# A change to a kernel

A Trainium2 kernel in Tile. Each change is traced through the code before it is run; then its result is given, and at the end why.

## The inputs

From the reference program:

~~~python
kernel_name = 'mk_adj_resnorm_d1_adj_64_67bb22'
def setup_inputs(seed: int = 0):
    np.random.seed(seed)
    _w = jnp.asarray
    def _rec_inputs():
        import jax
        import jax.numpy as jnp
        _gk = jax.random.key(seed)
        x = -0.000929 + 1 * jax.random.normal(jax.random.fold_in(_gk, 1), (8, 2048, 64), jnp.float32)
        _w = (1.0 + jnp.arange(2048, dtype=jnp.float32)) ** -0.5
        _w = _w / _w.mean()
        _pij = jnp.clip(0.00390625 * _w[:, None] * _w[None, :], 0.0, 1.0)
        _a = jax.random.uniform(jax.random.fold_in(_gk, 2), (2048, 2048)) < _pij
        adj = _a.astype(jnp.int32)
        return x, adj
    x, adj = _rec_inputs()
    def _L0_gnn_setup():
        import jax, jax.numpy as jnp
        import numpy as np
        NEG = -1e+16
        LN_EPS = 1e-05
        def _gat_layer(h, mask, b):
            scores = jnp.einsum('...nd,...md->...nm', h, h)
            scores = jnp.where(mask, scores, NEG)
            attn = jax.nn.softmax(scores, axis=-1)
            return jnp.einsum('...nm,...md->...nd', attn, h) + b
        key = jax.random.key(seed)
        ks = jax.random.split(key, 6)
        B, N, C, H, D = (8, 2048, 64, 4, 64)
        x = jax.random.normal(ks[0], (B, N, C), dtype=jnp.float32)
        graph = jax.random.randint(ks[1], (N, N), 0, 2, dtype=jnp.int32)
        bnd_h = float(np.sqrt(6.0 / (C + D)))
        Wh = jax.random.uniform(ks[2], (H, D, C), jnp.float32, -bnd_h, bnd_h)
        bh = jnp.zeros((H, D), jnp.float32)
        bnd_o = float(np.sqrt(6.0 / (H * D + D)))
        Wo = jax.random.uniform(ks[3], (D, H * D), jnp.float32, -bnd_o, bnd_o)
        bo = jnp.zeros((D,), jnp.float32)
        gamma = jnp.ones((D,), jnp.float32)
        beta = jnp.zeros((D,), jnp.float32)
        return {'x': x, 'graph': graph, 'Wh': Wh, 'bh': bh, 'Wo': Wo, 'bo': bo, 'gamma': gamma, 'beta': beta}
    _L0_gnn_all = _L0_gnn_setup()
    _L0_gnn_in = {k: v for k, v in _L0_gnn_all.items() if k in ('Wh', 'bh', 'Wo', 'bo', 'gamma', 'beta', )}
    del _L0_gnn_all
    return {
        "x": x,
        "adj": adj,
        "L0_gnn_Wh": _L0_gnn_in["Wh"],
        "L0_gnn_bh": _L0_gnn_in["bh"],
        "L0_gnn_Wo": _L0_gnn_in["Wo"],
        "L0_gnn_bo": _L0_gnn_in["bo"],
        "L0_gnn_gamma": _L0_gnn_in["gamma"],
        "L0_gnn_beta": _L0_gnn_in["beta"],
    }
~~~

## The kernel

This version passes the check below. Parts that the changes do not touch are left out, as marked.

~~~python
from contextlib import ExitStack
import math
import concourse.bass as bass
import concourse.tile as tile
from concourse import mybir
from concourse.masks import make_identity
from concourse._compat import with_exitstack
F32 = mybir.dt.float32
I32 = mybir.dt.int32
BF16 = mybir.dt.bfloat16
U8 = mybir.dt.uint8
U16 = mybir.dt.uint16
AF = mybir.ActivationFunctionType
OP = mybir.AluOpType
# ... lines 15 to 19 left out
HUB = 56
SET = 12
# ... lines 22 to 26 left out
def general_kernel(ctx: ExitStack, tc: tile.TileContext, x, adj, Wh, bh, Wo, bo, gamma, beta, out):
    nc = tc.nc
    B, N, C = x.shape
    H, D, _ = Wh.shape
    P = 128
    NB = N // P
    GI = 2
    GR = GI * P
    NG = NB // GI
    HP = H // 2
    HALF = N // 2
    const = ctx.enter_context(tc.tile_pool(name="const", bufs=1))
    big = ctx.enter_context(tc.tile_pool(name="big", bufs=1))
    epool = ctx.enter_context(tc.tile_pool(name="epool", bufs=4 * GI))
    work = ctx.enter_context(tc.tile_pool(name="work", bufs=1))
    small = ctx.enter_context(tc.tile_pool(name="small", bufs=8))
    psum = ctx.enter_context(tc.tile_pool(name="psum", bufs=2, space=bass.MemoryType.PSUM))
# ... lines 44 to 46 left out
        return psum.tile([P, 512], F32, tag="t", name=name)
    turn = [0]
# ... lines 49 to 54 left out
    ident = const.tile([P, P], F32, name="ident")
# ... lines 56 to 102 left out
    bias = {}
    def load_mask(r):
# ... lines 105 to 108 left out
        bias[r] = const.tile([P, N], BF16, name=f"bias{r}")
        nc.gpsimd.tensor_scalar(bias[r], st, 0.0, NEG, OP.is_le, OP.mult)
    class Unit:
# ... lines 112 to 115 left out
        def prepare(self):
# ... lines 117 to 121 left out
            n, rows = self.n, slice(self.b2 * C, (self.b2 + 1) * C)
            w = whT[rows, self.hp * P:(self.hp + 1) * P]
            xt = xT[self.bp]
# ... lines 125 to 139 left out
        def scores(self, g, step):
            n = self.n
            i, half = divmod(step, 2)
# ... lines 143 to 149 left out
            ps = [psum.tile([P, HALF], F32, tag="s", name=f"s{n}_{g}_{step}_{j}") for j in range(2)]
            for c in range(HALF // 512):
                for j in range(2):
                    rows = slice(j * D, (j + 1) * D)
                    c0 = half * HALF + c * 512
# ... lines 155 to 205 left out
        def project(self, g, z):
            p = bank(f"pp{self.n}_{g}")
            w = woT[:, self.hp, :]
            rows = slice(self.b2 * D, (self.b2 + 1) * D)
            nc.tensor.matmul(p[rows, :GR], w, z, start=True, stop=True)
# ... lines 211 to 213 left out
            hT = h2T[rows, g * GR:(g + 1) * GR]
            hN = h2N[:, g * GI:(g + 1) * GI, 2 * self.b2, :]
            pn = p[:, GR:GR + GI * D].rearrange("p (i d) -> p i d", i=GI)
            if self.hp == 0:
                nc.vector.tensor_copy(hT, p[rows, :GR])
                nc.vector.tensor_copy(hN, pn)
            else:
                nc.vector.tensor_add(hT, hT, p[rows, :GR])
                nc.vector.tensor_add(hN, hN, pn)
        def finish(self, g, z):
            n, K = self.n, 2 * GI
            p = bank(f"pf{n}_{g}")
            for i in range(GI):
                nc.tensor.transpose(p[:, i * P:(i + 1) * P], z[:, i * P:(i + 1) * P], ident)
                r = (g * GI + i) * P
                nc.tensor.transpose(p[:, GR + i * P:GR + (i + 1) * P], xT[self.bp][:, r:r + P], ident)
            rows = p.rearrange("p (s k d) -> p s k d", s=2, d=D)
            y = work.tile([P, K, D], F32, tag="y", name=f"y{n}_{g}", bufs=2)
            def norm(src, tag):
                st = small.tile([P, 4, K], F32, tag="st", name=f"st{n}_{g}_{tag}", bufs=2)
                sq = work.tile([P, K, D], F32, tag="rz", name=f"sq{n}_{g}_{tag}")
                nc.vector.tensor_reduce(st[:, 0, :], src, AX.X, OP.add)
                nc.vector.tensor_scalar(st[:, 0, :], st[:, 0, :], 1.0 / D, None, OP.mult)
                nc.vector.tensor_tensor(y, src, st[:, 0, :].unsqueeze(2).to_broadcast([P, K, D]), OP.subtract)
                nc.vector.tensor_mul(sq, y, y)
                nc.vector.tensor_reduce(st[:, 1, :], sq, AX.X, OP.add)
                nc.vector.tensor_scalar(st[:, 2, :], st[:, 1, :], 1.0 / D, EPS, OP.mult, OP.add)
                nc.gpsimd.tensor_tensor(st[:, 3, :], st[:, 2, :], mhalf, OP.pow)
                nc.vector.tensor_mul(y, y, st[:, 3, :].unsqueeze(2).to_broadcast([P, K, D]))
            norm(rows[:, 0], 0)
            nc.vector.tensor_mul(y, y, gam.unsqueeze(1).to_broadcast([P, K, D]))
            nc.vector.tensor_add(y, y, bet.unsqueeze(1).to_broadcast([P, K, D]))
            nc.vector.tensor_add(y, y, rows[:, 1])
# ... lines 247 to 258 left out
    todo = [(u, g) for u in units for g in range(NG)]
# ... lines 260 to 262 left out
    for k, (u, g) in enumerate(todo):
# ... lines 264 to 275 left out
        if u.second and u.bp + 1 < B // 2:
            if g == NG - 5:
                xst = load_x(u.bp + 1)
            if g == NG - 3:
# ... lines 280 to 290 left out
def fast_kernel(ctx: ExitStack, tc: tile.TileContext, x, adj, Wh, bh, Wo, bo, gamma, beta, out, flag):
    nc = tc.nc
    B, N, C = x.shape
    H, D, _ = Wh.shape
    P = 128
    NB = N // P
    Q = B // 2
    HP = H // 2
    K1 = D + 1
    PW = 2 * K1
    ROW = Q * PW
    PO = 2 * (D + 1)
    NS = (N - HUB) // SET
    NG = NS // 2
    M = SET * H
    GM = 2 * Q * SET
    SEG, KEEP = 8, 32
    FIRST = 60
    NR = (NS + FIRST - 1) // FIRST
    S10 = 10
    HALFN = N // 2
    assert NS * SET == N - HUB and NG * 2 == NS and HUB % 4 == 0 and NS % 2 == 0
    const = ctx.enter_context(tc.tile_pool(name="const", bufs=1))
    dram = ctx.enter_context(tc.tile_pool(name="scratch", bufs=1, space=bass.MemoryType.DRAM))
    stage = ExitStack()
    early = stage.enter_context(tc.tile_pool(name="early", bufs=1))
    rowp = stage.enter_context(tc.tile_pool(name="rowp", bufs=11))
    work = stage.enter_context(tc.tile_pool(name="work", bufs=2))
    begin = ExitStack()
# ... lines 320 to 325 stand in the diff
        return rowp.tile([P, Q, PW], F32, tag="rows", name=name)
    def sums(p):
        return slice(p * K1, (p + 1) * K1)
    ident = const.tile([P, P], F32, name="ident")
    make_identity(nc, ident)
    identb = const.tile([P, P], BF16, name="identb")
    nc.vector.tensor_copy(identb, ident)
    wnat = early.tile([P, H, C], F32, name="wnat")
    whT = early.tile([P, H * D], F32, name="whT")
    gram = early.tile([P, H, P], F32, name="gram")
    wos = early.tile([D, H * D], F32, name="wos")
    woT = early.tile([P, HP, D], F32, name="woT")
    bhp = early.tile([P, HP], F32, name="bhp")
    bob = early.tile([P, 2, D], F32, name="bob")
    gam = const.tile([P, D], F32, name="gam")
    bet = const.tile([P, D], F32, name="bet")
    table1 = dram.tile([N, ROW], F32, name="table1")
    table2 = dram.tile([N, ROW], F32, name="table2")
    NV = (NS + 7) // 8
# ... lines 345 to 355 stand in the diff
    over = const.tile([P, 12], F32, name="over")
    shifts = const.tile([P, 3], F32, name="shifts")
    ones = const.tile([P, 1], F32, name="ones")
    bits = const.tile([P, SET], I32, name="bits")
    xrow = {}
    def load_x(i):
        t = xrow[i] = rows_tile(f"x{i}")
        nc.vector.memset(t[:, :, 0:PW:PW - 1], 1.0)
        for p in range(2):
            nc.scalar.dma_start(out=t[:, :, 1 + p * D:1 + (p + 1) * D],
                                in_=x[p::2, i * P:(i + 1) * P, :].rearrange("q n c -> n q c"))
    def save_x(i):
        nc.sync.dma_start(out=table1[i * P:(i + 1) * P, :], in_=xrow[i].rearrange("n q c -> n (q c)"))
    NCH = HALFN
    in_round = [min(FIRST, NS - FIRST * r) for r in range(NR)]
    pieces = [(r, t, m) for r in range(NR) for t in range((in_round[r] + S10 - 1) // S10) for m in range(2)]
    load_x(0)
    hubraw = [early.tile([HUB, NCH], I32, tag="raw", name=f"hubraw{k}", bufs=3) for k in range(2)]
    for k in range(2):
        nc.sync.dma_start(out=hubraw[k], in_=adj[0:HUB, k * NCH:(k + 1) * NCH])
    for r in range(2):
        nc.sync.dma_start(out=wnat[half(r)], in_=Wh.rearrange("h d c -> d h c"))
# ... lines 378 to 385 left out
    nc.gpsimd.memset(shifts[:, 0:1], -SHIFT1)
    nc.gpsimd.memset(shifts[:, 1:2], -SHIFT2)
    nc.gpsimd.memset(gram, 0.0)
    powers = early.tile([120, P], BF16, name="powers")
    nc.gpsimd.memset(powers, 0.0)
    d = powers[:, :126].rearrange("p (g c) -> p g c", g=3)[:, :, :10]
    for k in range(SET):
        nc.gpsimd.affine_select(out=d, in_=d, pattern=[[0, 3], [-1, 10]], base=-10 * k, channel_multiplier=1,
                                compare_op=OP.not_equal, fill=float(1 << k))
    number = early.tile([P, 2, HALFN], U16, name="number")
# ... lines 396 to 398 left out
    def weights():
        pw = two("pw")
        for h in range(H):
            for r in range(2):
                w = wnat[half(r), h, :]
                nc.tensor.matmul(pw[half(r), r, h * D:(h + 1) * D], w, w, start=True, stop=True)
                nc.tensor.matmul(pw[half(r), r, (H + h) * D:(H + h + 1) * D], w, ident[half(r), half(r)],
                                 start=True, stop=True)
        for r in range(2):
            nc.vector.tensor_copy(gram[half(r), :, half(r)], pw[half(r), r, :H * D].rearrange("c (h e) -> c h e", h=H))
            nc.scalar.copy(whT[half(r), :], pw[half(r), r, H * D:])
        po = two("po")
        for hp in range(HP):
            nc.tensor.matmul(po[:, 0, hp * D:(hp + 1) * D], wos[:, hp * P:(hp + 1) * P], ident[:D, :D], start=True, stop=True)
        nc.vector.tensor_copy(woT.rearrange("p q d -> p (q d)"), po[:, 0, :HP * D])
    def turn(tp, rows):
        for q in range(Q):
            nc.tensor.transpose(tp[:, q * P:(q + 1) * P], rows[:, q, 1:1 + P], ident)
    def leaky(cat, n, name):
        z = work.tile([P, HP, 2, n], F32, tag="z", name=name, bufs=3)
        for hp in range(HP):
            nc.scalar.activation(z[:, hp], cat[:, :, hp * n:(hp + 1) * n], AF.Identity, bias=bhp[:, hp:hp + 1], scale=1.0)
        return z
    def leak(z):
        f = z.rearrange("p q s n -> p (q s n)")
        nc.vector.scalar_tensor_tensor(f, f, SLOPE, f, OP.mult, OP.max)
    def project(ot, cat, n):
        for hp in range(HP):
            for s in range(2):
                for j in range(2):
# ... lines 429 to 449 stand in the diff
        for t in range(2):
            for h in range(H):
                nc.tensor.matmul(py[:, t, h * 2 * HUB:(h + 1) * 2 * HUB], gram[:, h, :],
                                 xT[:, 2 * t:2 * t + 2, :HUB], start=True, stop=True)
            nc.vector.tensor_copy(yh[:, t, :].rearrange("p (n h) -> p n h", h=H),
                                  py[:, t, :H * 2 * HUB].rearrange("p (h n) -> p n h", h=H))
    def turn_x(i):
        tp = two(f"px{i}")
        turn(tp[:, 0, :], xrow[i])
        nc.scalar.copy(xT[:, :, i * P:(i + 1) * P], tp[:, 0, :].rearrange("c (q n) -> c q n", q=Q))
    def hub_scores(i, t):
        sp = two(f"sh{i}_{t}")
        for k in range(2):
            for p in range(2):
                for r in range(2):
                    nc.tensor.matmul(sp[half(r), p, k * HW:(k + 1) * HW],
                                     xT[half(p), 2 * t + k, i * P + r * 64:i * P + (r + 1) * 64],
                                     yh[half(p), t, k * HW:(k + 1) * HW], start=True, stop=True)
        e = es[t][:, :4 * HW]
        nc.vector.tensor_tensor(e.rearrange("p (a k n) -> p a k n", a=2, k=2),
                                sp[:, :, :2 * HW].rearrange("p a (k n) -> p a k n", k=2),
                                maskh[:, i, :].unsqueeze(1).unsqueeze(1).to_broadcast([P, 2, 2, HW]), OP.subtract)
        nc.scalar.activation(e, e, AF.Exp, bias=shifts[:, 0:1], scale=1.0)
    hubo = [two(f"oh{t}", "o") for t in range(2)]
    def hub_values(i, t):
        for v in range(2):
            for k in range(2):
                for p in range(2):
                    for u in range(2):
                        c0 = (2 * p + k) * HW + (2 * v + u) * HV
                        nc.tensor.matmul(hubo[t][half(u), v, k * PO + p * K1:k * PO + (p + 1) * K1], es[t][:, c0:c0 + 64],
                                         xrow[i][:, 2 * t + k, sums(p)], start=(i == 0 and k == 0 and p == 0),
                                         stop=(i == NB - 1), skip_group_check=True)
    def hub_end(t):
        op = hubo[t][:, :, :2 * PO].rearrange("a v (k c) -> a v k c", k=2)
        r = rall[:, NG + t, :].rearrange("a (v k p) -> a v k p", v=2, k=2)
        osb = keys[0][:, t * 512:(t + 1) * 512].rearrange("p (v k c) -> p v k c", v=2, k=2)
        nc.vector.reciprocal(r, op[:, :, :, 0:PO:PO - 1])
        nc.vector.tensor_tensor(osb.rearrange("a v k (p c) -> a v k p c", p=2),
                                op[:, :, :, 1:1 + 2 * D].rearrange("a v k (p c) -> a v k p c", p=2),
                                r.unsqueeze(4).to_broadcast([P, 2, 2, 2, D]), OP.mult)
        hub_osb[t] = osb
    def hub_later(t, new):
        n = 2 * HUB
        osb = hub_osb[t]
        def turn_back():
            pt = new(f"oth{t}", "T")
            for v in range(2):
                for k in range(2):
                    nc.tensor.transpose(pt[:, 0, (2 * v + k) * P:(2 * v + k + 1) * P], osb[:, v, k, :], ident)
            ot = held["oth", t] = work.tile([P, H, n], F32, tag="ot", name=f"otbh{t}")
            nc.scalar.copy(ot.rearrange("c h (w n) -> c h w n", w=8),
                           pt[:, 0, :].rearrange("c (w n) -> c w n", w=8)[:, :, :HV].rearrange("c w (n h) -> c h w n", h=H))
        def through_heads():
            cat = new(f"cath{t}", "C")
            project(held.pop(("oth", t)), cat, n)
            z = held["zh", t] = leaky(cat, n, f"zh{t}")
            leak(z)
        def to_table():
            z = held.pop(("zh", t))
            ph = new(f"hh{t}", "S")
            for p in range(2):
                for hp in range(HP):
                    v = z[:, hp, p, :].rearrange("d (v k m) -> d k v m", v=2, k=2)
                    nc.tensor.matmul(ph[half(p), 0, :n], woT[:, hp, :], v, start=(hp == 0), stop=(hp == HP - 1))
            nc.vector.tensor_copy(ownh[:, t, :], ph[:, 0, :n])
            nc.tensor.transpose(ph[:n, 1, :P], ownh[:, t, :], ident)
            r = rowts[t]
            nc.vector.tensor_tensor(r[:n, 1:1 + P], ph[:n, 1, :P], bob[:n].rearrange("n p d -> n (p d)"), OP.add)
            dst = table2[:HUB, :].rearrange("n (q c) -> q n c", q=Q)
            for k in range(2):
                nc.sync.dma_start(out=dst[2 * t + k], in_=r[k * HUB:(k + 1) * HUB])
        return [turn_back, through_heads, to_table]
    hub_osb = {}
    keys = [early.tile([P, HALFN], F32, name=f"keys{k}") for k in range(2)]
    cand = early.tile([P, SEG * KEEP], F32, name="cand")
    best = early.tile([P, P], F32, name="best")
    ahead = {}
    byset = adj[HUB:, :].rearrange("(k s) m -> k s m", s=NS)
    def load_adj(r, t, m):
        s0 = FIRST * r + S10 * t
        ns = min(S10, NS - s0)
        np_ = ns * SET
        raw = early.tile([120, NCH], I32, tag="raw", name=f"raw{r}_{t}_{m}", bufs=3)
        nc.sync.dma_start(out=raw[:np_], in_=byset[:, s0:s0 + ns, m * NCH:(m + 1) * NCH])
        if m == 0:
            ahead[r, t] = early.tile([120, 2, HALFN + 80], BF16, tag="a", name=f"a{r}_{t}", bufs=5)
        a = ahead[r, t]
        w = NCH // 2
        nc.gpsimd.tensor_scalar(a[:np_, :, m * w:(m + 1) * w], raw[:np_].rearrange("p (c h) -> p h c", h=2),
                                1.0, 0.0, OP.min, OP.max)
        if m == 1:
            c0 = (HUB + s0) // 2
            for h in range(2):
                d = a[:np_, h, c0:c0 + NS // 2 * SET].rearrange("p (k c) -> p k c", k=SET)[:, :, :ns // 2]
                nc.gpsimd.affine_select(out=d, in_=d, pattern=[[-ns, SET], [-2, ns // 2]], base=-h,
                                        channel_multiplier=1, compare_op=OP.not_equal, fill=1.0)
    def powers_of(ns, g):
        return powers[:ns * SET, g * 32:(g + 1) * 32] if ns == S10 else powers6[:ns * SET, g, :]
    last = NS % S10
    powers6 = early.tile([120, 3, 32], BF16, name="powers6")
    if last:
        nc.gpsimd.memset(powers6, 0.0)
    def make_powers6():
        g = in_round[NR - 1] // S10 % 3
        d = powers6[:last * SET, g, 10 * g:10 * g + last]
        for k in range(SET):
# ... lines 557 to 576 left out
    def pick(r):
# ... lines 578 to 582 left out
        def top(src, dst, last):
            def job():
                nc.vector.max(out=dst, in_=src)
                if not last:
                    nc.vector.match_replace(out=src, in_to_replace=dst, in_values=src, imm_value=-1.0)
# ... lines 588 to 602 left out
        def slots():
            nc.vector.tensor_copy(over[:, 2 * r + 1:2 * r + 2], best[:, P - 1:P])
            pb = two(f"pb{r}") if r == 0 else late_two(f"pb{r}")
            nc.tensor.transpose(pb[:, 0, :P], best, ident)
            for c, a, n in runs:
                nc.vector.tensor_copy(keysi[:, a:a + n], pb[:, 0, c:c + n])
            nc.vector.tensor_scalar(index[:, s0:s0 + n_r], keysi[:, s0:s0 + n_r], N - 1, None, OP.bitwise_and)
        todo.append(slots)
        def members(a, b):
            def job():
                w = b - a
                t = work.tile([P, 14, SET], I32, tag="member", name=f"member{a}")
                nc.vector.tensor_tensor(t[:, :w], keysi[:, a:b].unsqueeze(2).to_broadcast([P, w, SET]),
                                        bits.unsqueeze(1).to_broadcast([P, w, SET]), OP.bitwise_and)
                nc.vector.tensor_scalar(mask[:, a:b, :].rearrange("p s (k h) -> p (s k) h", h=H),
                                        t[:, :w].rearrange("p s k -> p (s k)").unsqueeze(2).to_broadcast([P, w * SET, H]),
                                        0.0, 255.0, OP.is_equal, OP.mult)
# ... lines 620 to 623 left out
    rows = {}
    held = {}
    def gather(table, s, layer, new):
        t = rows[layer, s] = new(f"g{layer}_{s}")
        nc.gpsimd.indirect_dma_start(out=t.rearrange("n q c -> n (q c)"), out_offset=None, in_=table,
                                     in_offset=bass.IndirectOffsetOnAxis(ap=index[:, s:s + 1], axis=0))
    def own_rows(m):
        w = min(4, NS - 4 * m)
        t = held["x", m] = work.tile([P, 2 * GM], F32, tag="xo", name=f"xo{m}", bufs=2)
        src = xT[:, :, HUB:].rearrange("c q (k s) -> c s q k", s=NS)[:, 4 * m:4 * m + w]
        nc.gpsimd.tensor_copy(t[:, :w * 48].rearrange("c (s q k) -> c s q k", s=w, q=Q), src)
    def columns(g, cat):
        n = min(4, NS - 4 * (g // 2)) * 48
        for k in range(2):
            nc.tensor.matmul(cat[:, k, 2 * GM:2 * GM + n], gram[:, g % 2 * 2 + k, :], held["x", g // 2][:, :n], start=True, stop=True)
    def keep_columns(g, cat):
        n = min(4, NS - 4 * (g // 2)) * 48
        if g % 2 == 0:
            held["y", g // 2] = work.tile([P, 2 * GM, H], F32, tag="yg", name=f"y{g // 2}", bufs=2)
        nc.scalar.copy(held["y", g // 2][:, :n, g % 2 * 2:g % 2 * 2 + 2], cat[:, :, 2 * GM:2 * GM + n].rearrange("p a n -> p n a"))
    def scores(g, sp):
        xt = held.pop(("T", 1, g)).rearrange("c j (q n) -> c j q n", q=Q)
        y = held["y", g // 2][:, g % 2 * GM:(g % 2 + 1) * GM, :].rearrange("p n h -> p (n h)")
        for j in range(2):
            for q in range(Q):
                for p in range(2):
                    for r in range(2):
                        nc.tensor.matmul(sp[half(r), p, (q * 2 + j) * M:(q * 2 + j + 1) * M], xt[half(p), j, q, half(r)],
                                         y[half(p), (j * Q + q) * M:(j * Q + q + 1) * M], start=True, stop=True)
    def weigh(g, sp):
        e = es[g % 2]
        nc.vector.tensor_tensor(e[:, :16 * M].rearrange("p (a q n) -> p a q n", a=2, q=Q),
                                sp[:, :, :8 * M].rearrange("p a (q n) -> p a q n", q=Q),
                                mask[:, 2 * g:2 * g + 2, :].rearrange("p s n -> p (s n)").unsqueeze(1).unsqueeze(1)
                                .to_broadcast([P, 2, Q, 2 * M]), OP.subtract)
    def lift(g):
        e = es[g % 2]
        nc.scalar.activation(e[:, :16 * M], e[:, :16 * M], AF.Exp, bias=shifts[:, 0:1], scale=1.0)
    OQ = 256
    def values(g, op):
        e = es[g % 2]
        for j in range(2):
            rw = rows.pop((1, 2 * g + j))
            for q in range(Q):
                for p in range(2):
                    c0 = (p * 8 + q * 2 + j) * M
                    o0 = q // 2 * OQ + q % 2 * (D + 2) + p
                    nc.tensor.matmul(op[half(p), j, o0:o0 + K1], e[:, c0:c0 + 64], rw[:, q, sums(p)], start=True, stop=True)
    def invert(g, op):
        v = op.rearrange("a j (k c) -> a (j k) c", k=2)[:, :, :2 * (D + 2)].rearrange("a w (s c) -> a w s c", s=2)
        osb = held["o", g] = work.tile([P, 4, 2, D], F32, tag="osb", name=f"osb{g}")
        r = rall[:, g, :].rearrange("a (w s) -> a w s", w=4)
        for p in range(2):
            nc.vector.reciprocal(r[half(p)], v[half(p), :, :, p * K1])
        nc.vector.tensor_tensor(osb, v[:, :, :, 1:K1], r.unsqueeze(3).to_broadcast([P, 4, 2, D]), OP.mult)
    def turned(op):
        return op.rearrange("a j (k c) -> a (j k) c", k=2)[:, :, 2 * (D + 2):2 * (D + 2) + 112]
    def turn_values(g, op):
        osb = held.pop(("o", g))
        for w in range(4):
            nc.tensor.transpose(turned(op)[:, w, :], osb[:112, w].rearrange("a s c -> a (s c)"), ident[:112, :112])
    def keep_values(g, op):
        ot = held["ot", g] = work.tile([P, H, GM], F32, tag="ot", name=f"otb{g}")
        v = turned(op)
        for p in range(2):
            nc.scalar.copy(ot.rearrange("c h (p w n) -> c p h w n", p=2, w=4)[:, p],
                           v[:, :, p * 64:p * 64 + M].rearrange("c w (n h) -> c h w n", h=H))
    def second_maps(g, ph):
        z = held.pop(("z", g))
        for hp in range(HP):
            for p in range(2):
                src = z[:, hp, :, p * 48:(p + 1) * 48].rearrange("k s (w n) -> k s w n", w=4)
# ... lines 696 to 702 stand in the diff
        dst = table2[HUB:, :].rearrange("(n s) (q c) -> s q n c", s=NS, q=Q)
        for j in range(2):
            nc.sync.dma_start(out=dst[2 * g + j], in_=r[j * 48:(j + 1) * 48])
    todo = {}
    def more(n):
        for _ in range(n):
            if pieces:
# ... lines 710 to 715 stand in the diff
    picks = []
    def some(n):
        for _ in range(n):
            if picks:
                picks.pop(0)()
    for e in es:
        nc.vector.memset(e[:, 4 * HW:], 1.0)
    pend = None
    for i in range(NB):
        if i + 4 < NB:
            load_x(i + 4)
        more(2 if i < 7 else 1)
        save_x(i)
        if i == 2:
            nc.gpsimd.memset(rall[:, NG:, :], 1.0)
            nc.gpsimd.memset(rall2, 1.0)
            nc.gpsimd.memset(over, 0.0)
            for k in range(SET):
                nc.gpsimd.memset(bits[:, k:k + 1], N << k)
            nc.gpsimd.memset(shifts[:, 2:3], EPS)
# ... lines 736 to 740 left out
        for t in range(2):
            hub_scores(i, t)
            if t == 0 and i + 1 < NB:
# ... lines 744 to 747 left out
            if t == 1 and i in (3, 6):
                make_keys(0, (i - 3) // 3, two)
                if i == 6:
                    picks = pick(0)
            if t == 1 and i in (9, 15):
                make_keys(1, (i - 9) // 6, two)
            some(3)
    hub_values(*pend)
    while picks:
        picks.pop(0)()
# ... lines 758 to 763 left out
    spot = const.tile([P, 2], F32, name="spot")
# ... lines 765 to 775 left out
    def late_two(name):
        return one(name, "T")
# ... lines 778 to 781 left out
    for i in range(-3, NG + 3):
        sp = one(f"s{i}", "S")
        if 0 <= i - 3 < NG:
            second_rows(i - 3, sp[:GM, 1, 384:512])
        if 0 <= i - 2 < NG:
            second_maps(i - 2, sp[:, 0, 384:384 + GM])
        if 0 <= i + 1 < NG:
            scores(i + 1, sp)
            weigh(i + 1, sp)
        if 0 <= i < NG:
            turn_values(i, op)
            keep_values(i, op)
        if 0 <= i + LOOK < NG and i > -3:
            if i >= 0:
                after(held["ot", i][0:1, H - 1, GM - 1:GM])
            gather(table1, 2 * (i + LOOK), 1, rows_tile)
        if 0 <= i + 1 < NG:
            lift(i + 1)
        if 0 <= i + LOOK < NG and i > -3:
            if i >= 0:
                after(es[(i + 1) % 2][0:1, 16 * M - 1:16 * M])
            gather(table1, 2 * (i + LOOK) + 1, 1, rows_tile)
        if i + 5 < NG and i % 2 and i >= -1:
            own_rows((i + 5) // 2)
        if 0 <= i + 3 < NG:
            tp = one(f"t{i + 3}", "T")
            for j in range(2):
                turn(tp[:, j, :], rows[1, 2 * (i + 3) + j])
        if i < NG:
            cat = one(f"cat{i}", "C")
        if 0 <= i + 3 < NG + NG % 2:
            columns(i + 3, cat)
        if 0 <= i < NG:
            project(held.pop(("ot", i)), cat, GM)
        if 0 <= i + 1 < NG:
# ... lines 817 to 825 stand in the diff
            t = held["T", 1, i + 3] = work.tile([P, 2, 512], F32, tag="xTg", name=f"xTg{i + 3}", bufs=3)
            nc.scalar.copy(t, tp)
        if 0 <= i < NG:
            held["z", i] = leaky(cat, GM, f"z{i}")
        if 0 <= i + 3 < NG + NG % 2:
            keep_columns(i + 3, cat)
        if i >= 0:
            some(1)
        if 0 <= i + 1 < NG:
            invert(i + 1, op)
        if i >= 0:
            if slow:
                slow.pop(0)()
            more(1)
            some(1 if i < 22 or i % 2 else 0)
            if todo3 and i == todo3[0][0]:
                make_keys(2, todo3.pop(0)[1], late_two)
            if not picks:
                ready = done
            if not picks and not todo3 and done < NS:
                picks = pick(2)
                done = NS
            assert i + 1 + LOOK >= NG or 2 * (i + 1 + LOOK) + 1 < ready
    assert not picks and not pieces and not todo3 and done == NS
    begin.close()
    stage.close()
    late = ctx.enter_context(tc.tile_pool(name="late", bufs=2))
    psum2 = ctx.enter_context(tc.tile_pool(name="psum2", bufs=1, space=bass.MemoryType.PSUM))
    def bank2(name, tag, bufs=1):
        return psum2.tile([P, 2, 512], F32, tag=tag, name=name, bufs=bufs)
    def rows2(name):
        return late.tile([P, Q, PW], F32, tag="rows", name=name, bufs=24)
    bd = [late.tile([P, 4, Q, 32], F32, name=f"bd{k}", bufs=1) for k in range(3)]
    for t in bd:
        nc.gpsimd.memset(t, 0.0)
    es2 = [late.tile([P, 2 * Q, 4, 32], F32, name=f"es2_{k}", bufs=1) for k in range(2)]
    esh = [late.tile([P, 912], F32, name=f"esh{k}", bufs=1) for k in range(2)]
    xrs = [late.tile([P, 8, D], F32, name=f"xr{k}", bufs=1) for k in range(5)]
    for k in range(2):
        nc.vector.memset(es2[k], 0.0)
        nc.vector.memset(esh[k][:, 896:], 1.0)
    for t in xrs:
        nc.gpsimd.memset(t, 1.0)
    nc.vector.memset(es2[0][:, :, :, 24:], 1.0)
# ... lines 870 to 877 stand in the diff
        for k, s in enumerate(sets[u]):
            xt = held["T", 2, s // 2].rearrange("c j (q n) -> c j q n", q=Q)
            for q in range(Q):
                nc.tensor.matmul(sp[q * 32:(q + 1) * 32, k, :], bd[u % 3][:, k, q, :], xt[:, s % 2, q, :], start=True, stop=True,
                                 tile_position=(0, q * 32))
        e = held["E", u] = late.tile([P, 4, P], F32, tag="eT", name=f"eT{u}", bufs=2)
        nc.scalar.activation(e[:, :w], sp[:, :w], AF.Exp, bias=shifts[:, 1:2], scale=1.0)
    def turn_scores(u, a):
        w = len(sets[u])
        e = held.pop(("E", u))
        te = psum2.tile([P, 4, P], F32, tag="E2", name=f"e2_{u}")
        for k in range(w):
            nc.tensor.transpose(te[:, k, :], e[:, k, :], ident)
        m = mask[:, sets[u][0]:sets[u][0] + w, :].rearrange("p s (k h) -> p s k h", h=H)[:, :, :, 0]
        on = late.tile([P, 4, SET], F32, tag="on", name=f"on{u}", bufs=2)[:, :w]
        nc.vector.tensor_scalar(on, m, 0.0, None, OP.is_equal)
        nc.vector.tensor_tensor(es2[a][:, :, :w, a * SET:(a + 1) * SET], te.rearrange("p k (b n) -> p b k n", n=16)[:, :, :w, :SET],
                                on.unsqueeze(1).to_broadcast([P, 2 * Q, w, SET]), OP.mult)
    W2 = D + 2
    def values2(op, sets, e, a, more):
        for k, s in enumerate(sets):
            rw = rows.pop((2, s))
            for f in range(2):
                for t in range(4):
                    q, p = 2 * f + t % 2, t // 2
                    nc.tensor.matmul(op[t * 32:(t + 1) * 32, f, k * W2 + p:k * W2 + p + K1], e[:, 2 * q + p, k, :],
                                     rw[:, q, sums(p)], start=(a == 0 and k == 0), stop=(k >= more), skip_group_check=True,
                                     tile_position=(0, t * 32))
    batches = {}
    def batch(u, v, k):
        if u not in batches:
            batches[u] = late.tile([P, 4, 8], F32, tag="var", name=f"var{u}", bufs=3)
            nc.vector.memset(batches[u], 1.0)
        return batches[u][:, 2 * k + v % 2, :]
    def norm(name, v, i, vals, dens, nb, xr, store):
        y = late.tile([P, 8, D], F32, tag="y", name=f"y_{name}", bufs=8)[:, :nb]
        st = late.tile([P, 2, 8], F32, tag="st", name=f"st_{name}", bufs=8)[:, :, :nb]
        at = [2 * v + 1 + (4 if v % 2 else 2), 2 * v + 1 + (8 if v % 2 else 6)]
        row = lambda t: t.unsqueeze(1).to_broadcast([P, nb, D])
        col = lambda t: t.unsqueeze(2).to_broadcast([P, nb, D])
        flat = lambda t: t.rearrange("p b d -> p (b d)")
        sqs = {}
        def first():
            r = rall2[:, i, :nb]
            for p in range(2):
                nc.vector.reciprocal(r[half(p)] if len(dens.shape) < 4 else r[half(p)].rearrange("p (f w) -> p f w", f=2),
                                     dens[half(p), ..., p * K1])
            nc.vector.tensor_tensor(y if len(vals.shape) < 4 else y.rearrange("p (f w) d -> p f w d", f=2), vals,
                                    col(r) if len(vals.shape) < 4 else
                                    r.rearrange("p (f w) -> p f w", f=2).unsqueeze(3).to_broadcast([P, 2, nb // 2, D]), OP.mult)
        def act():
            nc.vector.scalar_tensor_tensor(flat(y), flat(y), SLOPE, flat(y), OP.mult, OP.max)
# ... lines 930 to 933 left out
        def centre(k):
            def job():
                nc.vector.scalar_tensor_tensor(y, col(st[:, k, :]), -1.0 / D, y, OP.mult, OP.add)
                sqs[k] = late.tile([P, 8, D], F32, tag="sq", name=f"sq{k}_{name}", bufs=4)[:, :nb]
                nc.scalar.square(flat(sqs[k]), flat(y))
            return job
        def var(k):
            def job():
                nc.vector.tensor_reduce(batch(at[k], v, k)[:, :nb], sqs.pop(k), AX.X, OP.add)
            return job
        def scale(k):
            nc.vector.tensor_tensor(y, y, col(batch(at[k], v, k)[:, :nb]), OP.mult)
        def again():
            scale(0)
            nc.vector.tensor_tensor(y, y, row(gam), OP.mult)
# ... lines 949 to 951 left out
        def end():
            scale(1)
# ... lines 954 to 957 left out
    def nodes(t, v):
        s0 = 8 * v
        b0 = 2 * (t % 2) + t // 2
        def part(ap, a):
            w = min(4, NS - s0 - 4 * a)
            s = s0 + 4 * a
            return ap[b0::4, HUB:, :].rearrange("f (k s) c -> k f s c", s=NS)[:, :, s:s + w, :].rearrange("k f s c -> k f (s c)"), w
        return part
    def norm_sets(v, op):
        xr = xrs[v % 4]
        for t in range(4):
            for a in range(2):
                src, w = nodes(t, v)(x, a)
                p0 = t * 32 + a * SET
                dst = xr[p0:p0 + SET].rearrange("p (f w) c -> p f (w c)", f=2)[:, :, :w * D]
                nc.sync.dma_start(out=dst, in_=src)
        def store(y):
            for t in range(4):
                for a in range(2):
                    dst, w = nodes(t, v)(out, a)
                    p0 = t * 32 + a * SET
                    nc.sync.dma_start(out=dst, in_=y[p0:p0 + SET].rearrange("p (f w) c -> p f (w c)", f=2)[:, :, :w * D])
        view = op[:, :, :4 * W2].rearrange("p f (w c) -> p f w c", w=4)
        return norm(f"s{v}", v, v, view[:, :, :, 1:1 + D], view, 8, xr, store)
    def norm_hub(op):
        xr = xrs[4]
        for p in range(2):
            nc.sync.dma_start(out=xr[p * 64:p * 64 + HUB, :Q], in_=x[p::2, :HUB, :].rearrange("q n c -> n q c"))
        def store(y):
            for p in range(2):
                nc.sync.dma_start(out=out[p::2, :HUB, :].rearrange("q n c -> n q c"), in_=y[p * 64:p * 64 + HUB])
# ... lines 989 to 1033 stand in the diff
    jobs = {}
    def spread(u, parts):
        jobs.setdefault(u, []).insert(0, parts[0][0])
        jobs[u] += parts[0][1:]
        for k, part in enumerate(parts[1:]):
            jobs.setdefault(u + 1 + k, []).extend(part)
    def work_on(u):
        for job in jobs.pop(u, ()):
            job()
        if u in batches:
            v = batches[u].rearrange("p a b -> p (a b)")
            nc.scalar.activation(v, v, AF.Sqrt, bias=shifts[:, 2:3], scale=1.0 / D)
            nc.vector.reciprocal(v, v)
    def turn2(u):
        for g in sorted({s // 2 for s in sets[u]}):
            tp = bank2(f"t2_{g}", "T", 2)
            for j in range(2):
# ... lines 1051 to 1071 stand in the diff
        for k, r in enumerate((rall, rall2)):
            f = r.rearrange("p g k -> p (g k)")
            nc.vector.tensor_reduce(tot[:, 2 * k:2 * k + 1], f, AX.X, OP.add)
            nc.vector.tensor_reduce(tot[:, 2 * k + 1:2 * k + 2], f, AX.X, OP.min)
            nc.vector.tensor_scalar(tot[:, 2 * k:2 * k + 1], tot[:, 2 * k:2 * k + 1], math.exp(-LOG_LOW), None, OP.is_lt)
            nc.vector.tensor_scalar(tot[:, 2 * k + 1:2 * k + 2], tot[:, 2 * k + 1:2 * k + 2], math.exp(-LOG_TOP), None, OP.is_gt)
        nc.vector.tensor_reduce(tot[:, 4:5], over, AX.X, OP.max)
        nc.vector.tensor_scalar(tot[:, 4:5], tot[:, 4:5], float(N), None, OP.is_lt)
        nc.vector.tensor_reduce(tot[:, 5:6], tot[:, 0:5], AX.X, OP.min)
        pf = bank2("pf", "T", 2)
        nc.tensor.matmul(pf[0:1, 0, 0:1], tot[:, 5:6], ones, start=True, stop=True)
        fl = late.tile([1, 1], I32, name="fl", bufs=1)
        nc.vector.tensor_scalar(fl, pf[0:1, 0, 0:1], P - 0.5, None, OP.is_lt)
        nc.sync.dma_start(out=flag, in_=fl)
    spread(-1, norm_hub(oh2))
    for u in range(-1, NU + 12):
        new = list(sets[u + 5]) if u + 5 < NU else []
        for s in new:
            gather(table2, s, 2, rows2)
        if u + 1 < NU:
            scores2(u + 1)
        if 0 <= u < NU:
            a = u % 2
            if a == 0:
                op = bank2(f"o2_{u}", "O")
            values2(op, sets[u], es2[a], a, len(sets[u + 1]) if a == 0 else 0)
            if a == 1:
                spread(u, norm_sets(u // 2, op))
        if u + 3 < NU:
            turn2(u + 3)
            spread_own(u + 3)
        if u + 1 < NU:
            a = (u + 1) % 2
            if u + 3 == NU and len(sets[NU - 1]) < 4:
                nc.vector.memset(es2[a][:, :, len(sets[NU - 1]):, SET:2 * SET], 1.0)
# ... lines 1107 to 1110 left out
    assert not jobs
def gat_kernel(tc: tile.TileContext, x, adj, Wh, bh, Wo, bo, gamma, beta, out):
    nc = tc.nc
    with tc.tile_pool(name="flags", bufs=1, space=bass.MemoryType.DRAM) as pool:
# ... lines 1115 to 1142 left out
~~~

## The check

Each version is built for the chip and then run in the instruction-level simulator with its race detector on. The run must end, and the outputs must be finite and agree with the reference within bounds. A version can fail by a data race, a semaphore race, a deadlock, NaN or inf, wrong values, a read of memory that it has not written, or a refusal by the build. The simulator fills memory that was never written with NaN and refuses most reads of bytes that still belong to an earlier tile. Tile gives a tile its slot at its first write; tiles of one tag take their slots in the order in which the code first writes them, while other ready work may be reordered; a deadlock over slots is found when the kernel is built.

## Change 1, to the kernel above

~~~diff
--- before.py
+++ after.py
@@ -320,6 +320,8 @@
     psum = begin.enter_context(tc.tile_pool(name="psum", bufs=2, space=bass.MemoryType.PSUM))
     def two(name, tag="s", **kw):
         return psum.tile([P, 2, 512], F32, tag=tag, name=name, **kw)
+    def rows_in(m):
+        return SET * min(S10, NS - S10 * m) if m < NS2 - 1 else HUB
     def half(k):
         return slice(k * 64, (k + 1) * 64)
     def rows_tile(name):
@@ -345,11 +347,13 @@
     rall = const.tile([P, NG + 2, 8], F32, name="rall")
     rall2 = const.tile([P, NV + 1, 8], F32, name="rall2")
     xT = early.tile([P, Q, N], F32, name="xT")
-    own = const.tile([P, NG * GM], F32, name="own")
+    own = const.tile([P, Q, NS * SET], F32, name="own")
     ownh = const.tile([P, 2, 2 * HUB], F32, name="ownh")
     keysi = const.tile([P, NS], I32, name="keysi")
     index = const.tile([P, NS], I32, name="index")
     mask = const.tile([P, NS, M], U8, name="mask")
+    NS2 = (NS + S10 - 1) // S10 + 1
+    mask2 = const.tile([P, NS2, HUB], U8, name="mask2")
     maskh = const.tile([P, NB, HUB * H], U8, name="maskh")
     es = [early.tile([P, 912], F32, name=f"e{k}") for k in range(2)]
     rowts = [early.tile([P, PW], F32, name=f"rowt{k}") for k in range(4)]
@@ -429,21 +433,32 @@
                     h = 2 * hp + j
                     nc.tensor.matmul(cat[half(j), s, hp * n:(hp + 1) * n], whT[half(s), h * D:(h + 1) * D],
                                      ot[half(s), h, :], start=True, stop=True)
-    hubm = [early.tile([HUB, NCH], BF16, tag="a", name=f"hubm{k}", bufs=5) for k in range(2)]
+    hubm = early.tile([HUB, N], BF16, tag="a", name="hubm", bufs=5)
     HW = HUB * H
     HV = HW // 4
     def hub_mask():
         for k in range(2):
-            nc.vector.tensor_scalar(hubm[k], hubraw[k], 1.0, 0.0, OP.min, OP.max)
-        nc.vector.tensor_tensor(hubm[0][:, :HUB], hubm[0][:, :HUB], identb[:HUB, :HUB], OP.max)
+            nc.vector.tensor_scalar(hubm[:, k * NCH:(k + 1) * NCH], hubraw[k], 1.0, 0.0, OP.min, OP.max)
+        nc.vector.tensor_tensor(hubm[:, :HUB], hubm[:, :HUB], identb[:HUB, :HUB], OP.max)
         pm = two("pm")
         for m in range(NB):
-            nc.tensor.matmul(pm[:, m // 8, (m % 8) * HUB:(m % 8 + 1) * HUB], hubm[m // 8][:, m % 8 * P:(m % 8 + 1) * P],
+            nc.tensor.matmul(pm[:, m // 8, (m % 8) * HUB:(m % 8 + 1) * HUB], hubm[:, m * P:(m + 1) * P],
                              identb[:HUB, :HUB], start=True, stop=True)
         for k in range(2):
             nc.vector.tensor_scalar(
                 maskh[:, k * 8:(k + 1) * 8, :].rearrange("p m (n h) -> p (m n) h", h=H),
                 pm[:, k, :8 * HUB].unsqueeze(2).to_broadcast([P, 8 * HUB, H]), 0.0, 255.0, OP.is_equal, OP.mult)
+    def hub_mask2():
+        ps = two("pms")
+        hubs = early.tile([HUB, NS * SET], BF16, tag="a", name="hubs", bufs=5)
+        nc.vector.tensor_copy(hubs.rearrange("m (s k) -> m s k", k=SET), hubm[:, HUB:].rearrange("m (k s) -> m s k", s=NS))
+        nc.vector.memset(ps, 0.0)
+        for m in range(NS2):
+            src = hubs[:, S10 * SET * m:min(S10 * (m + 1), NS) * SET] if m < NS2 - 1 else hubm[:, :HUB]
+            nc.tensor.matmul(ps[:rows_in(m), m // 9, (m % 9) * HUB:(m % 9 + 1) * HUB], src, identb[:HUB, :HUB], start=True, stop=True)
+        for k in range(2):
+            nc.vector.tensor_scalar(mask2[:, k * 9:(k + 1) * 9, :].rearrange("p m n -> p (m n)"), ps[:, k, :9 * HUB],
+                                    0.0, 255.0, OP.is_equal, OP.mult)
     yh = early.tile([P, 2, 2 * HUB * H], F32, name="yh")
     def hub_columns():
         py = two("pyh")
@@ -696,7 +711,7 @@
                 dst = ph[half(p), :].rearrange("k (w s n) -> k s w n", w=4, s=2)
                 nc.tensor.matmul(dst, woT[:, hp, :], src, start=(hp == 0), stop=(hp == HP - 1))
     def second_rows(g, pr):
-        nc.tensor.transpose(pr, own[:, g * GM:(g + 1) * GM], ident)
+        nc.tensor.transpose(pr, held["m", g], ident)
     def keep_rows(g, pr):
         r = rowts[g % 4]
         nc.vector.tensor_tensor(r[:GM, 1:1 + P], pr, bob[:GM].rearrange("n p d -> n (p d)"), OP.add)
@@ -710,6 +725,7 @@
                 load_adj(*pieces.pop(0))
     more(2)
     hub_mask()
+    hub_mask2()
     weights()
     turn_x(0)
     hub_columns()
@@ -817,9 +833,13 @@
             op = one(f"o{i + 1}", "O")
             values(i + 1, op)
         if 0 <= i - 2 < NG:
-            nc.vector.tensor_copy(own[:, (i - 2) * GM:(i - 1) * GM], sp[:, 0, 384:384 + GM])
+            held["m", i - 2] = work.tile([P, GM], F32, tag="map", name=f"map{i - 2}", bufs=4)
+            nc.vector.tensor_copy(held["m", i - 2], sp[:, 0, 384:384 + GM])
         if 0 <= i - 3 < NG:
             keep_rows(i - 3, sp[:GM, 1, 384:512])
+            w = 2 * SET
+            nc.gpsimd.tensor_copy(own[:, :, (i - 3) * w:(i - 2) * w].rearrange("c q (s k) -> c q s k", s=2),
+                                  held.pop(("m", i - 3)).rearrange("c (s q k) -> c q s k", s=2, q=Q))
         if 0 <= i - 1 < NG:
             leak(held["z", i - 1])
         if 0 <= i + 3 < NG:
@@ -870,8 +890,8 @@
     def spread_own(u):
         w = len(sets[u])
         for p in range(2):
-            src = own[half(p), sets[u][0] * 48:(sets[u][0] + w) * 48]
-            nc.scalar.copy(bd[u % 3][half(p), :w, :, 16 * p:16 * p + SET], src.rearrange("c (k q n) -> c k q n", k=w, q=Q))
+            src = own[half(p), :, sets[u][0] * SET:(sets[u][0] + w) * SET]
+            nc.scalar.copy(bd[u % 3][half(p), :w, :, 16 * p:16 * p + SET], src.rearrange("c q (k n) -> c k q n", k=w))
     def scores2(u):
         w = len(sets[u])
         sp = psum2.tile([P, 4, P], F32, tag="S2", name=f"s2_{u}")
@@ -989,45 +1009,48 @@
         view = op[:, 0, :4 * W2].rearrange("p (q c) -> p q c", q=Q)
         return norm("h", -1, NV, view[:, :, 1:1 + D], view, Q, xr, store)
     def hub_block(w):
+        bysets = table2[HUB:, :].rearrange("(k s) c -> s k c", s=NS)
         for j in range(2):
-            t = rows["h", 2 * w + j] = rows2(f"gh{2 * w + j}")
             i = 2 * w + j
-            nc.sync.dma_start(out=t.rearrange("n q c -> n (q c)"), in_=table2[i * P:(i + 1) * P, :])
-    def hub_turn(w):
-        tp = bank2(f"th{w}", "T", 2)
-        for j in range(2):
-            turn(tp[:, j, :], rows["h", 2 * w + j])
-        t = held["T", "h", w] = late.tile([P, 2, 512], F32, tag="xTg", name=f"xTgh{w}", bufs=6)
-        nc.scalar.copy(t, tp)
+            t = rows["h", i] = rows2(f"gh{i}")
+            if i < NS2 - 1:
+                nc.sync.dma_start(out=t[:rows_in(i)].rearrange("n q c -> n (q c)"), in_=bysets[S10 * i:min(S10 * (i + 1), NS)])
+            else:
+                nc.sync.dma_start(out=t[:HUB].rearrange("n q c -> n (q c)"), in_=table2[:HUB, :])
     def hub_scores2(w):
         sp = [psum2.tile([P, 512], F32, tag=tag, name=f"s2h{w}_{tag}") for tag in ("S2", "E2")]
-        xt = held.pop(("T", "h", w)).rearrange("c j (q n) -> c j q n", q=Q)
         e = esh[w % 2]
         n = Q * HUB
         for j in range(2):
+            i = 2 * w + j
             for q in range(Q):
                 for p in range(2):
-                    for r in range(2):
-                        c0 = j * n + q * HUB
-                        nc.tensor.matmul(sp[p][half(r), c0:c0 + HUB], xt[half(p), j, q, half(r)],
-                                         ownh[half(p), q // 2, q % 2 * HUB:(q % 2 + 1) * HUB], start=True, stop=True)
-        m = maskh[:, 2 * w:2 * w + 2, :].rearrange("p j (k h) -> p j k h", h=H)[:, :, :, 0]
-        for p in range(2):
-            nc.vector.tensor_tensor(e[:, 2 * p * n:2 * (p + 1) * n].rearrange("p (j q n) -> p j q n", j=2, q=Q),
-                                    sp[p][:, :2 * n].rearrange("p (j q n) -> p j q n", j=2, q=Q),
-                                    m.unsqueeze(2).to_broadcast([P, 2, Q, HUB]), OP.subtract)
-        nc.scalar.activation(e[:, :4 * n], e[:, :4 * n], AF.Exp, bias=shifts[:, 1:2], scale=1.0)
+                    xt = own[half(p), q, S10 * SET * i:min(S10 * (i + 1), NS) * SET] if i < NS2 - 1 else \
+                        ownh[half(p), q // 2, q % 2 * HUB:(q % 2 + 1) * HUB]
+                    c0 = j * n + q * HUB
+                    nc.tensor.matmul(sp[p][:rows_in(i), c0:c0 + HUB], xt,
+                                     ownh[half(p), q // 2, q % 2 * HUB:(q % 2 + 1) * HUB], start=True, stop=True)
+        k = [rows_in(2 * w + j) for j in range(2)]
+        for a, b in [(0, 2)] if k[0] == k[1] else [(0, 1), (1, 2)]:
+            k0 = k[a]
+            ev = e[:k0, :4 * n].rearrange("s (p j x) -> s p j x", p=2, j=2)[:, :, a:b]
+            for p in range(2):
+                nc.vector.tensor_tensor(ev[:, p].rearrange("s j (q n) -> s j q n", q=Q),
+                                        sp[p][:k0, a * n:b * n].rearrange("s (j q n) -> s j q n", j=b - a, q=Q),
+                                        mask2[:k0, 2 * w + a:2 * w + b, :].unsqueeze(2).to_broadcast([k0, b - a, Q, HUB]), OP.subtract)
+            nc.scalar.activation(ev, ev, AF.Exp, bias=shifts[:k0, 1:2], scale=1.0)
     oh2 = bank2("oh2", "O")
     def hub_values2(w):
         e = esh[w % 2]
         n = Q * HUB
         for j in range(2):
             rw = rows.pop(("h", 2 * w + j))
+            k = rows_in(2 * w + j)
             for q in range(Q):
                 for p in range(2):
                     c0 = (2 * p + j) * n + q * HUB
-                    nc.tensor.matmul(oh2[half(p), 0, q * W2 + p:q * W2 + p + K1], e[:, c0:c0 + 64], rw[:, q, sums(p)],
-                                     start=(w == 0 and j == 0 and q == 0), stop=(w == NB // 2 - 1 and j == 1),
+                    nc.tensor.matmul(oh2[half(p), 0, q * W2 + p:q * W2 + p + K1], e[:k, c0:c0 + 64], rw[:k, q, sums(p)],
+                                     start=(w == 0 and j == 0 and q == 0), stop=(w == NS2 // 2 - 1 and j == 1),
                                      skip_group_check=True)
     NU = (NS + 3) // 4
     sets = [list(range(4 * u, min(4 * u + 4, NS))) for u in range(NU)]
@@ -1051,21 +1074,21 @@
                 turn(tp[:, j, :], rows[2, 2 * g + j])
             t = held["T", 2, g] = late.tile([P, 2, 512], F32, tag="xTg", name=f"xTg2_{g}", bufs=6)
             nc.scalar.copy(t, tp)
-    for w in range(-2, NB // 2 + 1):
-        if w + 2 < NB // 2:
-            hub_block(w + 2)
-        if w in (2, 4, 6, 7):
-            for s in sets[(w - 1) // 2]:
+    HB = NS2 // 2
+    assert NS2 % 2 == 0
+    for w in range(-5, HB + 1):
+        if 0 <= w + 5 < HB:
+            hub_block(w + 5)
+        if w in (0, 2, 4, 6):
+            for s in sets[w // 2]:
                 gather(table2, s, 2, rows2)
         if w in (2, 4):
             spread_own(w // 2 - 1)
-        if 0 <= w + 1 < NB // 2:
-            hub_turn(w + 1)
-        elif w + 1 < NB // 2 + 2 and w + 1 >= NB // 2:
-            turn2(w + 1 - NB // 2)
-        if 0 <= w < NB // 2:
+        if w >= HB - 1:
+            turn2(w - HB + 1)
+        if 0 <= w < HB:
             hub_scores2(w)
-        if 0 <= w - 1 < NB // 2:
+        if 0 <= w - 1 < HB:
             hub_values2(w - 1)
     def in_limits():
         tot = late.tile([P, 8], F32, name="tot", bufs=1)
~~~

### Trace

1. Hunks in order, with NS = 1992/12 = 166, NG = 83, NS2 = 18, HB = 9, GM = 96.
- `rows_in(m)`: 120 for m = 0..15, 72 for m = 16, 56 for m = 17.
- `own` becomes [P, 4, 1992], the same 7968 floats; new const `mask2` [128, 18, 56] U8, 1008 bytes.
- `hubm` becomes one [56, 2048] BF16 tile of tag "a" (bufs 5); `hub_mask2` adds `hubs` (tag "a"), PSUM tile "pms" (tag "s").
- `second_rows` reads `held["m", g]`.
- `hub_mask2()` is called after `hub_mask()`.
- Main loop: new work tag "map" (bufs 4), GpSimd copy into `own`.
- `spread_own` reads the new layout.
- `hub_block` loads by sets, `hub_turn` is removed, `hub_scores2` and `hub_values2` use `rows_in`.
- The hub loop runs w = -5..9; late tag "rows" (bufs 24), PSUM tags T, S2, E2, O.

2. Names and tag "a". `rows_in` reads `NS2` only when called, after its assignment. `hubm` is 4096 bytes, `hubs` 3984, an `a` tile 2·1104·2 = 4416, so the slot size is unchanged. First writes: a0_0 (`more(2)`), `hubm`, `hubs`: three of five slots, as with the two old tiles. The readers of `hubm` and `hubs` are the matmuls in `hub_mask2`, which need no `a` slot. Both free early.

3. `hub_mask2` contents. `hubs[m, s, k] = hubm[m, HUB + k·166 + s]`, matching node HUB + k·NS + s from `byset`. Block m = 0 takes columns 0:120, m = 16 takes 1920:1992 (72), m = 17 takes `hubm[:, :56]` with the diagonal already set by `OP.max`. The output sits in bank m // 9, columns up to 9·56 = 504 ≤ 512. Each matmul has `start=True, stop=True`; the Trainium skill, PSUM — Partial Sum Buffer, says the first flag clears written-bits and leaves data. So rows 120:128 (and 72:128, 56:128 for the last two blocks) keep the 0.0 of `nc.vector.memset(ps, 0.0)`, and the full-partition `tensor_scalar` reads only written bytes. Operands are both BF16, K = 56. `pm` and `ps` take the two "s" slots; `pw` follows once the VectorE readers of `pm` finish, which depend on nothing later.

4. The "map" tiles. Trip i writes map(i-2) from `sp[:, 0, 384:480]`, after `second_maps(i-2)` in the same trip. Trip i+1 transposes it in `second_rows` and pops it in the GpSimd copy. First: i = 2 writes map0, i = 3 reads it. Last: i = 84 writes map82, i = 85 = NG+2 reads it, and the range ends at NG+2. Two tiles are live against four slots. The GpSimd source is SBUF. Source [c, q, s, k] = [128, 4, 2, 12] equals the destination `own[:, :, 24g:24g+24]`; for g = 82 that is 1968:1992. The (s q k) order agrees with `keep_rows`, where `r[j*48:(j+1)*48]` goes to `dst[2g+j]` as [q, n]. Hence `own[c, q, 12s+k]` holds set s, member k. On GpSimd its neighbours include gathers and `own_rows`; the copy waits only on the VectorE copy of the previous trip.

5. Space in the first phase. Growth is 1008 bytes for `mask2` and 4·384 = 1536 for "map". The total is not formed here; growth of 2.5 KiB remains a small exposure. In the late phase no tag grows; PSUM tags stay T 4 banks, S2 1, E2 1, O 2 = 8.

6. `spread_own`. For u, columns sets[u][0]·12 onward, w·12 wide, rearranged to [c, k, q, n] = [64, w, 4, 12], equal to the `bd` slice. u = 41: sets 164, 165, columns 1968:1992. Consistent with step 4.

7. `hub_block`. `bysets[10i:10i+10]` is [s, k, c] = [10, 12, 520], so partition 12s+k holds node HUB + k·166 + s, the order of `own` and `hubs`. The destination is [120, 520]; `keep_rows` and `load_adj` already pair a 2-D SBUF side with a 3-D DRAM side, and the element counts agree (62400). i = 16 reads sets 160:166, 72 rows; i = 17 reads the 56 hub rows from `to_table`. All 2048 nodes appear once.

8. Does tag "rows" deadlock? First writes in order: w = -5..-1 give gh0..gh9 (10). w = 0: gh10, 11, sets[0] → 16. w = 1: +2 = 18, `hub_values2(0)` frees 2 → 16. w = 2: +2, +4 = 22, then 20. w = 3: gh16, 17 → 22, then 20. w = 4: +4 = 24, then 22. w = 5: 20. w = 6: +4 = 24, then 18+4 = 22 less nothing further: 24 − 2 = 22. w = 7, 8, 9 free two each → 16, the four gathered sets groups. The peak is 24 = bufs, and each release comes from a `hub_values2` written earlier. The main loop then starts with 16 live, as before; u = -1 gathers sets[4] (20), u = 0 gathers sets[5] (24) before `values2` frees four.

9. Coverage of the moved calls. Gathers: w = 0, 2, 4, 6 give sets[0..3]; the old (2, 4, 6, 7) gave 0, 1, 2, 3. `turn2(0)` at w = 8 and `turn2(1)` at w = 9 follow their gathers; `turn2(2)` comes at u = -1. `spread_own(0)`, `(1)` at w = 2, 4 are unchanged. The removed `hub_turn` carried only its own transposes and copy.

10. `hub_scores2`. `xt` and the moving operand both start at `half(p)`; M = rows_in(i), N = 56, columns up to 448 ≤ 512. The row tiles p = 0 and p = 1 write `sp[0]` and `sp[1]`, separate banks, so they do not access the same bank at the same time, which the Trainium skill, PSUM — Partial Sum Buffer, rules out for different row tiles. For w = 0..7 one pass covers 120 rows, both j. For w = 8, k = [72, 56]: pass (0,1) reads `sp[p][:72, 0:224]`, pass (1,2) reads `[:56, 224:448]`, each just written. `mask2[:k0, 16]`, `[:k0, 17]` match. The Exp covers only the same `ev`.

11. `hub_values2`: does `e[:k, c0:c0+64]` reach unwritten bytes? It runs 8 columns past each 56 block. For w = 0 and 1 all of columns 0:896 are written on 120 rows, and 896:912 by `memset(esh[k][:, 896:], 1.0)`; the last read is c0 = 840 to 904. For w = 8, p = 0, j = 0, q = 3: c0 = 168, columns 224:232 on rows 56:72 were not written in this trip, but `esh[0]` is one persistent tile and w = 6 left finite values there. These feed output partitions 56:64, which `norm_hub` does not store; their denominators are sums of positive exponentials entering `rall2`. `rw[:k]` reads exactly the loaded rows. `start` fires for p = 0 and p = 1 on different quadrants; `stop` at w = 8, j = 1 is the last trip.

12. Weighing. No certain fault was found. The riskiest new access is the spill in step 11, closed by `esh` being allocated once with `bufs=1` and fully written on earlier trips. Next is the exact fill of 24 "rows" slots, closed by the count in step 8. Remaining exposures are SBUF space (step 5) and builder acceptance of the new operand shapes. The forecast is a pass.

Verdict before the run: it passes the check (chance of passing: 77 in 100).

### Result

The version passed the check.

## Why change 1 passed

A near version read memory that it had not written, or went out of bounds:

~~~text
RuntimeError: Attempt to read data for psum tensor s2h8_S2_11769 (id: 429) accessed memory that's potentially conflicting with
  - s2h7_S2_11710 (line 1021, id: 425)
~~~

From that version to this one:

~~~diff
--- before.py
+++ after.py
@@ -1031,10 +1031,13 @@
                     nc.tensor.matmul(sp[p][:rows_in(i), c0:c0 + HUB], xt,
                                      ownh[half(p), q // 2, q % 2 * HUB:(q % 2 + 1) * HUB], start=True, stop=True)
-        k = rows_in(2 * w)
-        for p in range(2):
-            nc.vector.tensor_tensor(e[:k, 2 * p * n:2 * (p + 1) * n].rearrange("p (j q n) -> p j q n", j=2, q=Q),
-                                    sp[p][:k, :2 * n].rearrange("p (j q n) -> p j q n", j=2, q=Q),
-                                    mask2[:k, 2 * w:2 * w + 2, :].unsqueeze(2).to_broadcast([k, 2, Q, HUB]), OP.subtract)
-        nc.scalar.activation(e[:k, :4 * n], e[:k, :4 * n], AF.Exp, bias=shifts[:k, 1:2], scale=1.0)
+        k = [rows_in(2 * w + j) for j in range(2)]
+        for a, b in [(0, 2)] if k[0] == k[1] else [(0, 1), (1, 2)]:
+            k0 = k[a]
+            ev = e[:k0, :4 * n].rearrange("s (p j x) -> s p j x", p=2, j=2)[:, :, a:b]
+            for p in range(2):
+                nc.vector.tensor_tensor(ev[:, p].rearrange("s j (q n) -> s j q n", q=Q),
+                                        sp[p][:k0, a * n:b * n].rearrange("s (j q n) -> s j q n", j=b - a, q=Q),
+                                        mask2[:k0, 2 * w + a:2 * w + b, :].unsqueeze(2).to_broadcast([k0, b - a, Q, HUB]), OP.subtract)
+            nc.scalar.activation(ev, ev, AF.Exp, bias=shifts[:k0, 1:2], scale=1.0)
     oh2 = bank2("oh2", "O")
     def hub_values2(w):
~~~

The weakest place is the last trip of `hub_scores2`, w = 8, where the two blocks differ in height: `rows_in(16)` = 12·6 = 72 and `rows_in(17)` = 56. The matmuls write `sp[p][:rows_in(i), c0:c0 + HUB]`, so with n = 224 columns 224:448 get only rows 0:56. `sp` is a new tile in every call, with tags "S2" and "E2" in `psum2` (`bufs=1`), so its unwritten bytes still belong to the previous trip's tile.

The rule is the check's, confirmed by the message: most reads of bytes that still belong to an earlier tile are refused, as this one was. The near version took `k = rows_in(2 * w)` = 72 for both blocks and read `sp[p][:k, :2 * n]`, which includes rows 56:72 of columns 224:448. The message names that pair: `s2h8_S2` conflicting with `s2h7_S2`. For w = 0..7 both heights are 120, which protected the same read there.

This version splits the pass with `[(0, 2)] if k[0] == k[1] else [(0, 1), (1, 2)]` and `k0 = k[a]`, so `sp[p][:k0, a * n:b * n]` covers only bytes just written. `hub_values2` contracts over `e[:k]` with `k = rows_in(2 * w + j)`. Its 8-column spill into unrefreshed rows stays inside the persistent `esh[0]`, filled on earlier trips. The chip: not run.

The trace in hindsight. Step 10 decided it: passes (0,1) and (1,2) read `[:72, 0:224]` and `[:56, 224:448]`, each just written. Step 12 ranked the `esh` spill as riskiest; the near version broke at the `sp` read. Step 8's totals stand: w = 5 ends at 20, w = 6 peaks at 24 and ends at 22, and w = 7, 8, 9 bring it to 16; its aside "18+4 = 22" is the same count in another order. Step 2 is false where it calls the matmuls in `hub_mask2` the readers of `hubm` and `hubs`, "which need no `a` slot": `hubm` is also read by the matmuls of `hub_mask` and by the `tensor_copy` that first writes `hubs`, and that copy does need an "a" slot. This does no harm, because only three of the five slots are in use. Step 12's "fully written" holds for rows 0:120 of `esh` only, which are all the rows that are read. Step 11's "does not store" rested on `store` slices that are printed. The pass settles SBUF space, operand acceptance and the 24-slot fill.

To carry over. When a change gives blocks of one freshly allocated PSUM tile different partition counts, check on the last, ragged trip that every reader's row count and column range stay within what was written to that tile for that block.
